# A change to a kernel

A Trainium2 kernel in raw Bass. Each change is traced through the code before it is run; then its result is given, and at the end why.

## The inputs

From the reference program:

~~~python
kernel_name = 'mk_cond_resid_d4_seqx_r2_c32cd9'
~~~

The reference program's inputs, by name, type and shape:

~~~text
x: float32 [2, 2048, 512]
cond_512: float32 [2, 256]
itok_BxS_0_999: int32 [2, 2048]
itok_BxS_0_4: int32 [2, 2048]
cond_64: float32 [2, 64]
fside_Bx32_0: float32 [2, 32]
mask_BxS_ik0: int32 [2, 2048]
L0_cond_k_aff_w: float32 [512, 256]
L0_cond_k_aff_b: float32 [512]
L0_cond_k_w: float32 [512, 512]
L0_cond_k_b: float32 [512]
L0_cond_o_aff_w: float32 [512, 256]
L0_cond_o_aff_b: float32 [512]
L0_cond_o_w: float32 [512, 512]
L0_cond_o_b: float32 [512]
L1_cond_W_dec: float32 [256, 15390]
L1_cond_b_dec: float32 [15390]
L1_cond_V: float32 [30, 512]
L2_cond_weight: float32 [512, 512]
L2_cond_bias: float32 [512]
L2_cond_affine_w: float32 [512, 256]
L2_cond_affine_b: float32 [512]
L3_cond_pw_g: float32 [500, 512]
L3_cond_pw_b: float32 [500, 512]
L3_cond_cp_g: float32 [5, 512]
L3_cond_cp_b: float32 [5, 512]
L3_cond_tm_g: float32 [5, 512]
L3_cond_tm_b: float32 [5, 512]
L3_cond_ms_g: float32 [3, 512]
L3_cond_ms_b: float32 [3, 512]
L3_cond_mem_W1: float32 [256, 512]
L3_cond_mem_b1: float32 [512]
L3_cond_mem_W2: float32 [512, 512]
L3_cond_mem_b2: float32 [512]
L3_cond_mem_g: float32 [512]
L3_cond_mem_be: float32 [512]
L3_cond_noi_W1: float32 [64, 512]
L3_cond_noi_b1: float32 [512]
L3_cond_noi_W2: float32 [512, 512]
L3_cond_noi_b2: float32 [512]
L3_cond_noi_g: float32 [512]
L3_cond_noi_be: float32 [512]
L3_cond_res_W1: float32 [32, 512]
L3_cond_res_b1: float32 [512]
L3_cond_res_W2: float32 [512, 512]
L3_cond_res_b2: float32 [512]
L3_cond_res_g: float32 [512]
L3_cond_res_be: float32 [512]
L3_cond_int_W1: float32 [3072, 512]
L3_cond_int_b1: float32 [512]
L3_cond_int_W2: float32 [512, 512]
L3_cond_int_b2: float32 [512]
L3_cond_int_g: float32 [512]
L3_cond_int_be: float32 [512]
L3_cond_aw: float32 [6]
~~~

## The kernel

This version passes the check below. Parts that the changes do not touch are left out, as marked.

~~~python
import numpy as np
import concourse.bass as bass
from concourse import mybir
from contextlib import ExitStack
F32 = mybir.dt.float32
F32R = mybir.dt.float32r
I32 = mybir.dt.int32
ALU = mybir.AluOpType
ACT = mybir.ActivationFunctionType
AX = mybir.AxisListType.X
B, N, F = 2, 2048, 512
P = 128
T = B * N // P
TB = N // P
C = F // P
H = 16
D = F // H
Q = P // D
PR = D // 2
S = 256
BIG = 2.0 ** 98
DEMOD_K, STYLE_O = range(2)
G = 4
WIDE = G * P
GROUPS = T // G
TABLE_BATCH, TABLE_COMP, TABLE_SCALE = 0, B, B + 5
TABLE = B + 5 + 3
LOW = 32
RANK = 30
MLPS = ("mem", "noi", "res")
MLP_ROWS = 3 * LOW
BLOCKS = ("h", "t", "m", "n", "r", "s")
def allocator(nc, ctx, sems):
    def sb(name, shape, dt=F32):
        return ctx.enter_context(nc.sbuf_tensor(name, shape, dt))
    def ps(name, shape):
        return ctx.enter_context(nc.psum_tensor(name, shape, F32))
    def sem(name):
        sems.append(nc.alloc_semaphore(name=name))
        return sems[-1]
    return sb, ps, sem
def staged(nc, stage, *args):
    sems = []
    stage(nc, sems, *args)
    nc.clear_and_free_semaphores(sems)
    nc.all_engine_barrier()
SOFTMAX = ("mx", "low", "e", "total", "rinv", "a", "at")
NORM = ("stats", "mean", "var", "rstd", "shift")
KEYS = ("scaled", "biased", "turned")
MIX = ("back", "styled", "turned")
def nth(links, link, k):
    return len(links) * (k - 1) + links.index(link) + 1
def later(t, n):
    return t >= n
def row(vector, partitions):
    return vector.rearrange("(a f) -> a f", a=1).to_broadcast((partitions, vector.shape[0]))
def styles_turned(nc, out, aff, cond):
    for i in range(C):
        for c in range(S // P):
            mm = nc.tensor.matmul(out[:, i, :], aff[:, c, i * P:(i + 1) * P], cond[:, c, :], start=c == 0, stop=c == S // P - 1)
    return mm
def square_sums(nc, out, wsq, stsq):
    for o in range(C):
        for c in range(C):
            mm = nc.tensor.matmul(out[:, o, :], wsq[:, c, o * P:(o + 1) * P], stsq[:, c, :], start=c == 0, stop=c == C - 1)
    return mm
def diagonals(nc, diag, ident, column):
    for c in range(C):
        last = nc.vector.tensor_scalar(diag[:, c, :], ident[:, :], column[:, c:c + 1], None, ALU.mult)
    return last
def raw_source(I, item):
    weight = I[item] if isinstance(item, str) else I["int_W1"][item * F:(item + 1) * F, :]
    return weight.rearrange("(c p) f -> p c f", p=P)
def flat(tile):
    return tile[:, :, :].rearrange("p c f -> p (c f)")
# ... lines 76 to 91 left out
    yield "first_end", 2
    yield "split", "t"
    yield "chunk", 2
    yield "chunk", 3
    yield "attend", T + 6
    if engine == "POOL":
        yield "refine", -2
    if engine == "ACT":
        yield "lift", 1
    yield "begin", 0
    if engine == "DVE":
        yield "lift", 1
    yield "attend", T + 7
    if engine == "ACT":
        yield "split", "s"
    yield "refine", -1
    if engine == "SP":
        yield "refine", 0
    if engine != "ACT":
        yield "split", "s"
    yield "split", "h"
    if engine != "SP":
        yield "refine", 0
    yield "split", "out"
    for s in range(1, T + 2):
        yield "refine", s
def run_order(engine, attend, prepare, split, refine, lift=None, low_rank=None, chunk=None, begin=None, first_end=None):
    for kind, s in order(engine):
        if kind == "attend":
            attend(s, lambda o, s=s: 0 <= s - o < T)
            prepare(s)
        elif kind == "split":
            split(s)
        elif kind == "refine":
            refine(s, lambda o, s=s: 0 <= s - o < T)
        elif kind == "lift" and lift:
            lift(s)
        elif kind == "low_rank" and low_rank:
            low_rank(s)
        elif kind == "chunk" and chunk:
            chunk(0, s)
        elif kind == "begin" and begin:
            begin()
        elif kind == "first_end" and first_end:
            first_end(0, s)
SPLITS = ("x", "t", "s", "h", "out")
def body(nc, sems, I, A, M, ident, cond, style_t, demod_t, wv, table_t, u_dram, a_dram, x1_dram, out):
    out_tiles = out.rearrange("(t p) f -> t p f", p=P)
    U_AT, ROUNDS = 5, -(-RANK // Q)
    U_END = U_AT + 2 * (ROUNDS - 1)
    O_AT = 2 * G
    FOLD_AT = T - 3
    SECOND = GROUPS // B
    gain_s = 1.0 / float(np.sqrt(S))
    raw = A["raw"]
    (wk_hi, wk_lo), (wo_hi, wo_lo) = A["W"]
    bc, mask_lr, mask_rr, bias_k, bias_o = A["bc"], A["mask_lr"], A["mask_rr"], A["bias_k"], A["bias_o"]
    x_in, xh, xl, kb, kt, k_diag, v, low_s, e, at, at_diag, om, oh, ol, xb = (
        A[n] for n in ("x_in", "xh", "xl", "kb", "kt", "k_diag", "v", "low", "e", "at", "at_diag", "om", "oh", "ol", "xb"))
    mx, total, rinv = A["mx"], A["total"], A["rinv"]
    cond_wide, u_row, u_got, u_t_room, v_rows, v_t, r_rows_room, a_buf, tab_part, fold = (
        A[n] for n in ("cond_wide", "u_row", "u_got", "u_t", "v_rows", "v_t", "r_rows", "a_buf", "tab_part", "fold"))
    u_t, r_rows = u_t_room[0:B * LOW, :], r_rows_room[0:B * LOW, :]
    aff, aff_bt, wsq, style2, stsq, vareps, minus_half, bias_t, last_w, last_b, last_u, last_m = (
        A[n] for n in ("aff2", "aff2_bt", "wsq2", "style2_t", "stsq2", "vareps2", "minus_half2", "bias2_t", "last_w", "last_b", "last_u", "last_m"))
    Wt, u_parts, v_parts, tab, tables = M["W"], M["u_parts"], M["v_parts"], M["tab"], M["tables"]
    scale2, bias2, bias1, codes, ids = (tables[n] for n in ("scale2", "bias2", "bias1", "codes", "ids"))
    half, xt, fh, fl, z, y, x3s, xn, h1, tt, ss, h, g_out, f2, o, path, comp, scal = (
        M[n] for n in ("half", "xt", "fh", "fl", "z", "y", "x3s", "xn", "h1", "tt", "ss", "h", "g_out", "f2", "o", "path", "comp", "scal"))
    out_raw, a_stage, b2, gain, shift, id_rows, one_hot, pid = (
        M[n] for n in ("out_raw", "a_stage", "b2", "gain", "shift", "id_rows", "one_hot", "pid"))
    stats, mean_var, var_eps, inverse, rstd, shift_n = (M[n] for n in ("stats", "mean_var", "var_eps", "inverse", "rstd", "shift_n"))
    hi, lo = M["hi"], M["lo"]
    ones = v_t[:, :, :, :].rearrange("p c b k -> p (c b k)")[:, 0:P]
    pick, select, sq_wide, row_sums = A["pick"], A["select"], A["sq_wide"], u_row
    affs = (wsq[:, 0:2, :], wsq[:, 2:4, :])
    aff_ob = om
    diag_k = (xb[2][:, :].rearrange("p (c q) -> p c q", c=C), v_rows[:, :].rearrange("p (c q) -> p c q", c=C))
    w_raw, w_sq = A["w_raw"], A["w_sq"]
    mlp_w1 = (raw[0][:, 0:2, :], raw[0][0:64, 2, :], raw[0][0:32, 3, :])
    mlp_w2 = raw[1:4]
    mlp_h1, mlp_h2, mlp_t = xb[0], xb[2], u_got[:, 0:C * MLP_ROWS].rearrange("p (c r) -> p c r", c=C)
    vec_b1, vec_b2, vec_g, vec_be = a_buf[0], a_buf[1], u_t_room, r_rows_room
    table_at = tab_part
    aff_kbt, stsq_ko, vareps_ko, half_ko = A["aff_kbt"], A["stsq_ko"], A["vareps_ko"], A["half_ko"]
    aw, aw_max, aw_low, aw_exp, aw_sum, aw_inv = (A[n] for n in ("aw", "aw_max", "aw_low", "aw_exp", "aw_sum", "aw_inv"))
    c64_wide, c32_wide = A["c64_wide"], A["c32_wide"]
    mlp_stats, mlp_mv, mlp_var, mlp_rstd = (A[n] for n in ("mlp_stats", "mlp_mv", "mlp_var", "mlp_rstd"))
    staged_raw = {"x": raw[0], "t": raw[1], "s": raw[2], "h": raw[3], "out": out_raw}
    block_of = {"t": 1, "s": 5, "h": 0}
    LN1, LN2, LN3 = range(3)
    names = ("x3", "t", "s", "h", "g")
    with ExitStack() as ctx:
        _, ps, sem = allocator(nc, ctx, sems)
        with ExitStack() as early:
            _, ps0, _ = allocator(nc, early, [])
            ps_k = ps0("ps_k", [P, F])
            ps_s = ps0("ps_s", [P, PR, D])
            ps_vt = ps0("ps_vt", [P, PR // Q, P])
            ps_v = ps0("ps_v", [P, PR, H, 2])
            ps_t = ps0("ps_t", [P, C, P])
            ps_o = ps0("ps_o", [P, F])
            ps_u = ps0("ps_u", [P, F])
            ps_x = ps0("ps_x", [P, F])
        ps_y = ps("ps_y", [P, WIDE])
        tp = [ps(f"tp{i}", [P, C, P]) for i in range(3)]
        ps_3 = ps("ps_3", [P, F])
        ps_4 = ps("ps_4", [P, F])
        ps_z = ps("ps_z", [P, WIDE])
        ps_v2 = ps("ps_v2", [P, WIDE])
        ps_tab = ps_u
        ps_first = ps_x[:, 0:C * B].rearrange("p (c b) -> p c b", c=C)
        ps_pairs = ps_x[:, 0:2 * C * B].rearrange("p (c j b) -> p c j b", c=C, j=2)
        ps_h = ps_u
        ps_h_t = ps_o[:, 0:C * MLP_ROWS].rearrange("p (c r) -> p c r", c=C)
        ps_rows_t = ps_o[:, 0:C * MLP_ROWS].rearrange("p (c r) -> p c r", c=C)
        ps_diag = (ps_o[:, :], ps_t[:, :, :].rearrange("p c q -> p (c q)"))
        ps_style_o = (ps_t[:, :, :].rearrange("p c q -> p (c q)"), ps_v[:, :, :, :].rearrange("p a h c -> p (a h c)"))
        x3_turned = tp[0][:, :, :].rearrange("p c q -> p (c q)")
        ps_style = ps_x[:, 0:C * B].rearrange("p (c b) -> p c b", c=C)
        ps_last = ps_x[0:B * LOW, C * B:C * B + B]
        ps_turned = ps_x[:, 0:C * B * LOW].rearrange("p (c k) -> p c k", c=C)
        ps_v_t = ps_x[:, 0:C * LOW].rearrange("p (c k) -> p c k", c=C)
        ps_demod = ps_x[:, 0:C * B].rearrange("p (c b) -> p c b", c=C)
        ps_bias = ps_x[:, C * B:3 * C * B].rearrange("p (n c b) -> p n c b", n=2, c=C)
        style_k_in = sem("style_k_in")
        aff_o_in = sem("aff_o_in")
        wk_in = [sem(f"wk_in{c}") for c in range(C)]
        wo_in = sem("wo_in")
        mlp1_in = sem("mlp1_in")
        mlp2_in = sem("mlp2_in")
        vec_in = sem("vec_in")
        ones_ready = sem("ones_ready")
        select_ready = sem("select_ready")
        square_ready = [sem(f"square_ready{j}") for j in range(2)]
        demod_ready = sem("demod_ko_ready")
        diag_ready = sem("diag_k_ready")
        wide_mm = sem("wide_mm")
        demod_bc_ready = sem("demod_bc_ready")
        style_o_mm = sem("style_o_mm")
        style_bc_ready = sem("style_bc_ready")
        wsplit_hi = [sem(f"wsplit_hi{j}") for j in range(2)]
        wsplit_lo = [sem(f"wsplit_lo{j}") for j in range(2)]
        rows_turned = sem("table_rows_turned")
        table_ready = sem("table_t_ready")
        aw_step = sem("aw_step")
        consts_in = sem("consts_in")
        bias_in = sem("attn_bias_in")
        mask_ready = sem("mask_ready")
# ... lines 241 to 342 left out
        def has_o(s):
            return 0 <= s - O_AT < T
        def u_round(s):
            r, odd = divmod(s - U_AT, 2)
            return r, not odd and 0 <= r < ROUNDS
        def ranks(r):
            return [(g, Q * r + g) for g in range(Q) if Q * r + g < RANK]
        def dec(r, g):
            return raw[2 * (r % 2) + g // 2][:, 2 * (g % 2):2 * (g % 2) + 2, :]
        def front(s):
            g, k = (s + 5) // G, (s + 5) % G
            return g, k, g < GROUPS
        @block.sync
        def _(sp):
# ... lines 357 to 461 left out
                    sp.wait_ge(x_sum_ready, 3)
                    sp.wait_ge(tab_used, 4)
                    sp.dma_start(raw[1][:, :, :], raw_source(I, 1)).then_inc(raw_in[1], 16)
                if FOLD_AT <= s < FOLD_AT + C:
                    n = s - FOLD_AT
                    sp.wait_ge(a_sum_ready, 2 * n + 1)
                    sp.dma_start(a_dram[:, n, :], a_buf[1][:, :]).then_inc(a_stored[n % 2], 16)
                if s == T + 2:
                    sp.dma_start(raw[3][:, :, :], raw_source(I, 0)).then_inc(raw_in[3], 16)
                if s == T + 4:
                    sp.wait_ge(mix_step, nth(MIX, "turned", T))
                    sp.wait_ge(mix_step, nth(MIX, "styled", T))
                    sp.wait_ge(scores_done, T)
                    sp.dma_start(out_raw[:, :, :], raw_source(I, "int_W2")).then_inc(out_raw_in, 16)
                    sp.wait_ge(mixed, T)
                    sp.dma_start(shift[:, :], row(I["int_be"], P)).then_inc(tables_in, 16)
            def split(n):
                if n == "s":
                    for p in range(3):
                        count = len(range(p, T, 3))
                        if p == (T - 1) % 3:
                            sp.wait_ge(x1_ready, T)
                            sp.dma_start(x1_dram[GROUPS - 1, :, C - 1, :], xb[p][:, :]).then_inc(x1_stored[p], 16)
                    sp.wait_ge(o_done, T)
                    for tile, src in ((b2, "int_b2"), (gain, "int_g")):
                        sp.dma_start(tile[:, :], row(I[src], P)).then_inc(tables_in, 16)
            def load(g):
                if later(g, 2):
                    sp.wait_ge(turned["x3"], G * (g - 1))
                    sp.wait_ge(lo_ready["x3"], G * (g - 1))
                else:
                    sp.wait_ge(mixed, T)
                sp.dma_start(xt[g % 2][:, :, :], x1_dram[g]).then_inc(x1_in[g % 2], 16)
            def refine(s, has):
                g, k, ahead = front(s)
                f = s - 2
                if has(0):
                    if later(s, 1):
                        sp.wait_ge(hot_ready, s)
                    sp.dma_start(id_rows[:, :], I["id_rows"][s]).then_inc(rows_in, 16)
                if k == 3 and g + 1 < GROUPS:
                    if g + 1 == GROUPS - 1:
                        for p in range(3):
                            sp.wait_ge(x1_stored[p], 16 * len(range(p, T, 3)))
                    load(g + 1)
                if has(2):
                    sp.wait_ge(o_ready, f + 1)
                    sp.dma_start(out_tiles[f], o[:, :]).then_inc(stored, 16)
                if k == 3 and g + 1 == SECOND:
                    for c in range(2):
                        sp.wait_ge(a_stored[c], 16 * 2)
                        sp.dma_start(a_stage[c][:, :], a_dram[:, c, :]).then_inc(a_back[c], 16)
                if k == 0 and g == SECOND:
                    for c in range(2, C):
                        sp.wait_ge(a_lo_ready, C + c - 1)
                        sp.dma_start(a_stage[c % 2][:, :], a_dram[:, c, :]).then_inc(a_back[c % 2], 16)
            run_order("SP", attend, prepare, split, refine)
            sp.wait_ge(stored, 16 * T)
        def product(out_ps, a, w, first=True, last=True):
            terms = [(x, w_, c) for c in range(C) for x, w_ in ((hi[a], w[0]), (hi[a], w[1]), (lo[a], w[0]))]
            for n, (x, w_, c) in enumerate(terms):
                mm = nc.tensor.matmul(out_ps[:, :], x[:, c, :], w_[:, c, :], start=first and n == 0, stop=last and n == len(terms) - 1)
            return mm
        def product_turned(out_ps, at_, w, x_hi, x_lo):
            terms = [(x, w_, c) for c in range(C) for x, w_ in ((x_hi, w[0]), (x_hi, w[1]), (x_lo, w[0]))]
            for n, (x, w_, c) in enumerate(terms):
                mm = nc.tensor.matmul(out_ps[:, :], w_[:, c, at_], x[:, c], start=n == 0, stop=n == len(terms) - 1)
            return mm
        def turn(src, bank):
            for c in range(C):
                mm = nc.tensor.transpose(bank[:, c, :], src[:, c * P:(c + 1) * P], ident[:, :])
            return mm
        @block.tensor
        def _(pe):
            pe.wait_ge(style_k_in, 16 * 3)
            styles_turned(nc, ps_first, affs[0], cond).then_inc(style_step, 1)
            def row_sum(wsq_):
                for c in range(C):
                    mm = nc.tensor.matmul(ps_x[LOW * c:LOW * c + LOW, :], sq_wide[:, c, :], wsq_[:, c, :], start=True, stop=True)
                return mm
            def column_sum():
                for c in range(C):
                    mm = nc.tensor.matmul(ps_first[:, c, :], row_sums[:, c * P:(c + 1) * P], pick[:, 0:B], start=True, stop=True)
                return mm
            def attend(s, has):
                if has(2):
                    t, p = s - 2, s % 2
                    pe.wait_ge(k_step, nth(KEYS, "turned", t + 1))
                    if later(t, 1):
                        pe.wait_ge(v_ready, t)
                    else:
                        pe.wait_ge(mask_ready, 2)
                        pe.wait_ge(diag_zero, 3)
                    for m in range(PR // Q):
                        mm = nc.tensor.transpose(ps_vt[:, m, :], kt[p][:, Q * m:Q * m + Q, :].rearrange("p g h -> p (g h)"), ident[:, :])
                    mm.then_inc(v_turned, 1)
                    pe.wait_ge(k_diag_ready, t + 1)
                    if later(t, 1):
                        pe.wait_ge(softmax_step, nth(SOFTMAX, "low", t))
                    nc.tensor.matmul(ps_s[:, :, :], mask_lr[:, :], mask_rr[:, :], start=True, stop=False, skip_group_check=True)
                    for j in range(PR):
                        m, g = divmod(j, Q)
                        mm = nc.tensor.matmul(ps_s[D * g:D * g + D, Q * m:Q * m + Q, :], kt[p][:, j, :], k_diag[p][:, j, :, :],
                                              start=False, stop=True, skip_group_check=True)
                    mm.then_inc(scores_done, 1)
                if has(3):
                    t, p = s - 3, (s + 1) % 2
                    pe.wait_ge(at_diag_ready, t + 1)
                    pe.wait_ge(v_ready, t + 1)
                    if later(t, 1):
                        pe.wait_ge(mix_step, nth(MIX, "back", t))
                    else:
                        pe.wait_ge(style_bc_ready, B)
                    for j in range(PR):
                        m, q = divmod(j, Q)
                        mm = nc.tensor.matmul(ps_v[D * q:D * q + D, Q * m:Q * m + Q, :, :], v[p][:, m, D * q:D * q + D], at_diag[:, j, :, :],
                                              start=True, stop=True)
                    mm.then_inc(mixed, 1)
                if has(0):
                    pe.wait_ge(xl_ready, s + 1)
                    if later(s, 1):
                        pe.wait_ge(k_step, nth(KEYS, "scaled", s))
                    else:
                        pe.wait_ge(wsplit_lo[0], C)
                    terms = [(x, w_, c) for c in range(C) for x, w_ in ((xh, wk_hi), (xh, wk_lo), (xl, wk_hi))]
                    for n, (x, w_, c) in enumerate(terms):
                        mm = nc.tensor.matmul(ps_k[:, :], x[:, c, :], w_[:, c, :], start=n == 0, stop=n == len(terms) - 1)
                    mm.then_inc(k_done, 1)
                if has_o(s):
                    n = s - O_AT
                    g, fo = divmod(n, G)
                    pe.wait_ge(ol_ready, G * (g + 1))
                    if later(n, 1):
                        pe.wait_ge(x1_ready, n)
                    else:
                        pe.wait_ge(wsplit_lo[1], C)
                        pe.wait_ge(table_ready, 6)
                    product_turned(ps_o, slice(fo * P, (fo + 1) * P), (wo_hi, wo_lo), oh[g % 2], ol[g % 2]).then_inc(o_done, 1)
                r, due = u_round(s)
                if due:
                    pe.wait_ge(dec_in[r % 2], 16 * sum(len(ranks(i)) for i in range(r % 2, r + 1, 2)))
                    if later(r, 1):
                        pe.wait_ge(u_row_ready, r)
                    else:
                        pe.wait_ge(mlp_step, 7)
                    for c in range(S // P):
                        for g, k in ranks(r):
                            mm = nc.tensor.matmul(ps_u[D * g:D * g + D, :], cond_wide[:, c, :], dec(r, g)[:, c, :],
                                                  start=c == 0, stop=c == S // P - 1)
                    mm.then_inc(dec_used, 1)
                if has(4):
                    t = s - 4
                    pe.wait_ge(mix_step, nth(MIX, "styled", t + 1))
                    if later(t, 1):
                        pe.wait_ge(ol_ready, t)
                    else:
                        pe.wait_ge(style_bc_ready, B)
                    for c in range(C):
                        mm = nc.tensor.transpose(ps_t[:, c, :], om[:, c * P:(c + 1) * P], ident[:, :])
                    mm.then_inc(mix_step, 1)
            def table_product(item, n):
                held = raw[{2: 0, 3: 1, 0: 2, 4: 1, 5: 2, 1: 1}[item]]
                for c in range(C):
                    mm = nc.tensor.matmul(ps_tab[LOW * c:LOW * c + TABLE, :], table_t[:, item, c, :], held[:, c, :],
                                          start=n == 0, stop=n == 5)
                mm.then_inc(tab_used, 1)
            def fold_products(c):
                if later(c, 1):
                    pe.wait_ge(a_sum_ready, 2 * c)
                else:
                    pe.wait_ge(const_ready, 2)
                    pe.wait_ge(part_ready, 1)
                for half in range(2):
                    cols = slice(half * F // 2, (half + 1) * F // 2)
                    for b, bank in enumerate((ps_x, ps_u)):
                        low = slice(b * LOW, (b + 1) * LOW)
                        mm = nc.tensor.matmul(bank[:, cols], u_t[low, c * P:(c + 1) * P], r_rows[low, cols], start=True, stop=True)
                        if half == 1:
                            mm.then_inc(a_mm, 1)
            def turn_rows(src, out_ps):
                for c in range(C):
                    mm = nc.tensor.transpose(out_ps[:, c, :], src[0:MLP_ROWS, c * P:(c + 1) * P], ident[0:MLP_ROWS, 0:MLP_ROWS])
                return mm
            def prepare(s):
                if s == -1:
                    pe.wait_ge(style_step, 3)
                    pe.wait_ge(square_ready[0], C)
                    row_sum(w_sq[0]).then_inc(squares_step, 1)
                    pe.wait_ge(consts_in, 16 * 4)
                    pe.wait_ge(squares_step, 2)
                    column_sum().then_inc(squares_step, 1)
                if s == 0:
                    pe.wait_ge(diag_ready, 1)
                    nc.tensor.matmul(ps_diag[0], ones, diag_k[0], start=True, stop=True).then_inc(wide_mm, 1)
                    pe.wait_ge(mlp1_in, 16 * 5)
                    pe.wait_ge(cond_wide_ready, 1)
                    for c in range(S // P):
                        nc.tensor.matmul(ps_h[0:LOW, :], cond_wide[:, c, :], mlp_w1[0][:, c, :], start=c == 0, stop=c == S // P - 1)
                    nc.tensor.matmul(ps_h[LOW:2 * LOW, :], c64_wide[:, :], mlp_w1[1], start=True, stop=True)
                    nc.tensor.matmul(ps_h[2 * LOW:MLP_ROWS, :], c32_wide[:, :], mlp_w1[2], start=True, stop=True).then_inc(mlp_step, 1)
                    pe.wait_ge(diag_ready, 2)
                    nc.tensor.matmul(ps_diag[1], ones, diag_k[1], start=True, stop=True).then_inc(wide_mm, 1)
                if s == 1:
                    pe.wait_ge(aff_o_in, 16 * 3)
                    pe.wait_ge(squares_step, 4)
                    for j, weight in enumerate((affs[1], aff)):
                        for c in range(S // P):
                            at_row = LOW * (j * S // P + c)
                            mm = nc.tensor.matmul(ps_x[at_row:at_row + LOW, :], cond_wide[:, c, :], weight[:, c, :], start=True, stop=True)
                    mm.then_inc(style_step, 1)
                    pe.wait_ge(mlp_step, 3)
                    pe.wait_ge(demod_bc_ready, 1)
                    turn_rows(mlp_h1, ps_h_t).then_inc(mlp_step, 1)
                if s == 2:
                    pe.wait_ge(style_step, 5)
                    pe.wait_ge(select_ready, B)
                    pe.wait_ge(demod_bc_ready, B)
                    for b in range(B):
                        nc.tensor.matmul(ps_style_o[b], select[:, b, :], row_sums[:, :], start=True, stop=True).then_inc(style_o_mm, 1)
                    for c in range(C):
                        mm = nc.tensor.matmul(ps_pairs[:, c, :, :], row_sums[:, c * P:(c + 1) * P], pick[:, B:3 * B], start=True, stop=True)
                    mm.then_inc(style_step, 1)
                    pe.wait_ge(mlp_step, 5)
                    pe.wait_ge(mlp2_in, 16 * 3)
                    for c in range(C):
                        for j in range(3):
                            mm = nc.tensor.matmul(ps_h[LOW * j:LOW * j + LOW, :], mlp_t[:, c, LOW * j:LOW * j + LOW], mlp_w2[j][:, c, :],
                                                  start=c == 0, stop=c == C - 1)
                    mm.then_inc(mlp_step, 1)
                if s == 3:
                    pe.wait_ge(style_step, 9)
                    pe.wait_ge(square_ready[1], C)
                    row_sum(w_sq[1]).then_inc(squares_step, 1)
                    pe.wait_ge(wo_in, 16 * 2)
                    turn_rows(table_at, ps_rows_t).then_inc(rows_turned, 1)
                if s == 5:
                    pe.wait_ge(squares_step, 6)
                    column_sum().then_inc(squares_step, 1)
                if s == 6:
                    pe.wait_ge(mlp_step, 14)
                    pe.wait_ge(table_ready, 3)
                    turn_rows(mlp_h2, ps_rows_t).then_inc(rows_turned, 1)
                if s == 7:
                    pe.wait_ge(small_in, 16 * 8)
                    pe.wait_ge(squares_step, 8)
                    for c in range(S // P):
                        mm = nc.tensor.matmul(ps_last, last_w[:, c, :, :], cond[:, c, :], start=c == 0, stop=c == S // P - 1)
                    mm.then_inc(style_mm, 1)
                if s == 9:
                    pe.wait_ge(low_rows_in, 16 * 6)
                    pe.wait_ge(style_ready, 1)
                    for c in range(C):
                        mm = nc.tensor.transpose(ps_v_t[:, c, :], v_rows[0:LOW, c * P:(c + 1) * P], ident[0:LOW, 0:LOW])
                    mm.then_inc(v_step, 1)
                if s == 18:
                    pe.wait_ge(raw_in[3], 16)
                    pe.wait_ge(v_step, 3)
                    for c in range(C):
                        half = slice(B * LOW * (c % 2), B * LOW * (c % 2 + 1))
                        mm = nc.tensor.matmul(ps_x[half, :], v_t[:, c, :, :], raw[3][:, c, :], start=c < 2, stop=c >= 2)
                    mm.then_inc(r_step, 1)
                if s == 20:
                    pe.wait_ge(raw_in[0], 16)
# ... lines 725 to 744 left out
                if s == 26:
# ... lines 746 to 749 left out
                    for c in range(C):
                        nc.tensor.matmul(ps_bias[:, 0, c, :], v_rows[0:LOW, c * P:(c + 1) * P], last_u[0:LOW, :], start=True, stop=True)
                    for c in range(C):
                        mm = nc.tensor.matmul(ps_bias[:, 1, c, :], r_rows[:, c * P:(c + 1) * P], last_m[:, :], start=True, stop=True)
                    mm.then_inc(bias_mm, 1)
                if FOLD_AT <= s < FOLD_AT + C:
# ... lines 756 to 759 left out
                if s == FOLD_AT + C:
                    pe.wait_ge(part_ready, 1)
                    pe.wait_ge(tab_row_in, 16)
                    pe.wait_ge(a_sum_ready, 2 * C)
                    nc.tensor.matmul(ps_x[0:TABLE, :], fold[:, :], tab_part[:, :], start=True, stop=True).then_inc(fold_step, 1)
            def split(n):
                pass
            def chunk(g, fo):
# ... lines 768 to 773 left out
                else:
                    pe.wait_ge(fold_step, 3)
                    pe.wait_ge(v_split, 2)
                nc.tensor.matmul(ps_v2[:, :], v_parts[:, cols], z[:, :], start=True, stop=True).then_inc(v_done, 1)
                if fo == 0 and g == SECOND:
                    pe.wait_ge(a_lo_ready, 2 * C)
# ... lines 780 to 815 left out
            def begin():
                turn_x3(0)
            def refine(s, has):
# ... lines 819 to 873 left out
                if has(0):
# ... lines 875 to 879 left out
                    if c == 0:
                        pe.wait_ge(fold_step, 3)
                    nc.tensor.matmul(ps_3[:, :], one_hot[:, :], tab[:, :], start=False, stop=True).then_inc(l3_done, 1)
            run_order("PE", attend, prepare, split, refine, None, low_rank, chunk, begin)
        @block.scalar
        def _(act):
            def split_high(j, c):
                nc.scalar.activation((wk_hi, wo_hi)[j][:, c, :], w_raw[j][:, c, :], ACT.Copy).then_inc(wsplit_hi[j], 1)
# ... lines 888 to 890 left out
            def diagonal(dst, src):
                for q in range(Q):
                    g = slice(D * q, D * q + D)
                    last = nc.scalar.activation(dst[g, :, q, :], src[g, :, :], ACT.Copy)
                return last
# ... lines 896 to 941 left out
            def prepare(s):
                r, due = u_round(s if s == U_END else s - 1)
                if due and s <= U_END:
                    act.wait_ge(dec_used, r + 1)
                    if later(r, 1):
                        act.wait_ge(u_stored, 16 * Q * r)
                    else:
                        act.wait_ge(squares_step, 7)
                    nc.scalar.activation(u_row[:, :], ps_u[:, :], ACT.Copy).then_inc(u_row_ready, 1)
                if s == -1:
                    act.wait_ge(squares_step, 1)
                    nc.scalar.activation(row_sums[:, :], ps_x[:, :], ACT.Copy).then_inc(squares_step, 1)
                if s == 1:
                    act.wait_ge(style_step, 4)
                    act.wait_ge(squares_step, 3)
                    nc.scalar.activation(row_sums[:, :], ps_x[:, :], ACT.Copy).then_inc(style_step, 1)
                if s == 4:
                    act.wait_ge(squares_step, 5)
                    nc.scalar.activation(row_sums[:, :], ps_x[:, :], ACT.Copy).then_inc(squares_step, 1)
                if s == 0:
                    for b in range(B):
                        act.wait_ge(wide_mm, b + 1)
                        nc.scalar.activation(bc[:, DEMOD_K, b, :], ps_diag[b], ACT.Copy).then_inc(demod_bc_ready, 1)
                        if b == 0:
                            act.wait_ge(mlp_step, 2)
                            nc.scalar.activation(mlp_h1[0:MLP_ROWS, :], mlp_h1[0:MLP_ROWS, :], ACT.Silu).then_inc(mlp_step, 1)
                    act.wait_ge(aw_step, 2)
                    nc.scalar.activation(aw_exp[:, :], aw_low[:, :], ACT.Exp).then_inc(aw_step, 1)
                if 2 <= s < 2 + C:
                    act.wait_ge(wo_in, 16 * 2)
                    split_high(1, s - 2)
                if s == 19:
                    act.wait_ge(r_step, 1)
                    nc.scalar.activation(r_rows[:, :], ps_x[0:B * LOW, :], ACT.Copy).then_inc(r_step, 1)
                if s == 25:
                    act.wait_ge(demod2_step, 1)
                    act.wait_ge(u_stored, 16 * RANK)
                    nc.scalar.activation(row_sums[:, :], ps_x[:, :], ACT.Copy).then_inc(demod2_step, 1)
                if s == 28:
                    act.wait_ge(u_step, 1)
                    act.wait_ge(tab_used, 6)
                    nc.scalar.activation(tab_part[:, :], ps_tab[:, :], ACT.Copy).then_inc(part_ready, 1)
                if FOLD_AT < s <= FOLD_AT + C:
                    c = s - FOLD_AT - 1
                    act.wait_ge(a_sum_ready, 2 * (c + 1))
                    nc.scalar.activation(Wt["2"][0][:, c, :], a_buf[0][:, :], ACT.Copy).then_inc(a_hi_ready, 1)
            def split(n):
# ... lines 989 to 1006 left out
                else:
                    act.wait_ge(out_raw_in, 16)
                    act.wait_ge(w_lo_ready, 4)
                    nc.scalar.activation(w[:, :, :], out_raw[:, :, :], ACT.Copy).then_inc(w_hi_ready, 1)
            def high(n, t, bank, used, count):
                act.wait_ge(turned[n], t + 1)
                if count > 0:
                    act.wait_ge(used, count)
                else:
                    act.wait_ge(o_done, T)
                nc.scalar.activation(hi[n][:, :, :], bank[:, :, :], ACT.Copy).then_inc(hi_ready[n], 1)
            def normalize(k, t, dst, src):
                act.wait_ge(norm_step[k], nth(NORM, "shift", t + 1) + (k == LN3 and t == T - 1))
                nc.scalar.activation(dst, src, ACT.Identity, bias=shift_n[:, k:k + 1], scale=rstd[:, k:k + 1]).then_inc(applied[k], 1)
            def second_high(j):
                act.wait_ge(a_back[j % 2], 16 * (j // 2 + 1))
                nc.scalar.activation(Wt["2"][0][:, j, :], a_stage[j % 2][:, :], ACT.Copy).then_inc(a_hi_ready, 1)
# ... lines 1024 to 1033 left out
            def lift(g):
                act.wait_ge(x1_in[g % 2], 16 * (g // 2 + 1))
                if later(g, 1):
                    act.wait_ge(l2_done, C * g)
                else:
                    act.wait_ge(k_done, T)
                nc.scalar.activation(fh[:, :, :], xt[g % 2][:, :, :], ACT.Copy).then_inc(x1_hi_ready, 1)
                if g == SECOND:
                    second_high(0)
                    second_high(1)
            def low_rank(g):
                if g == SECOND:
                    second_high(2)
                    second_high(3)
                act.wait_ge(u_done, g + 1)
                if later(g, 1):
                    act.wait_ge(v_done, C * g)
                else:
                    act.wait_ge(v_split, 2)
                    act.wait_ge(bias_mm, 1)
                nc.scalar.activation(z[:, :], ps_z[:, :], ACT.Copy).then_inc(z_hi_ready, 1)
            def begin():
                act.wait_ge(x3_ready, C)
                act.wait_ge(a_stored[0], 16 * 2)
                act.wait_ge(a_stored[1], 16 * 2)
                nc.scalar.activation(hi["x3"][:, :, :], xt[0][:, :, 0:P], ACT.Copy).then_inc(hi_ready["x3"], 1)
                act.wait_ge(k_done, T)
                normalize(LN1, 0, xn[:, :], x3_turned)
            def refine(s, has):
                g, k, ahead = front(s)
                b, c, d, f = s + 1, s, s - 1, s - 2
                if b == 0:
                    low_rank(g)
                if has(1):
                    act.wait_ge(l3_done, d + 1)
                    if later(d, 1):
                        act.wait_ge(turned["g"], d)
                    else:
                        act.wait_ge(w_lo_ready, 5)
                    nc.scalar.activation(g_out[:, :], ps_3[:, :], ACT.Silu).then_inc(g_ready, 1)
                if has(0):
                    high("t", c, tp[1], l3_done, c)
                if has(2):
                    normalize(LN3, f, f2[:, :], f2[:, :])
                if has(-1) and b > 0:
                    act.wait_ge(h1_ready, b)
                    act.wait_ge(t_ready, b)
                    act.wait_ge(s_ready, b)
                    normalize(LN1, b, xn[:, :], x3_turned)
                if ahead and k >= 1:
                    layer2_out(g, k - 1)
                if has(1):
                    high("g", d, tp[2], l4_done, d)
                if has(0):
                    high("s", c, tp[1], l3_done, c)
                if d == T - 1:
                    act.wait_ge(norm_step[LN3], nth(NORM, "var", T) + 1)
                    nc.scalar.activation(rstd[:, LN3:LN3 + 1], inverse[:, :], ACT.Sqrt).then_inc(norm_step[LN3], 1)
                if ahead and k == 0 and g >= 2:
                    lift(g)
                if has(-1):
                    act.wait_ge(h1b_ready, b + 1)
                    normalize(LN2, b, h1[:, :], h1[:, :])
                if ahead and k == 3:
                    layer2_out(g, 3)
                if has(0):
                    high("h", c, tp[0], l3t_done, c + 1)
                if has(-1) and b > 0:
                    q, i = divmod(b, G)
                    act.wait_ge(l3x_done, b)
                    nc.scalar.activation(hi["x3"][:, :, :], xt[q % 2][:, :, i * P:(i + 1) * P], ACT.Copy).then_inc(hi_ready["x3"], 1)
                if ahead and k == 0 and b > 0:
                    low_rank(g)
            run_order("ACT", attend, prepare, split, refine, lift, low_rank, layer2_out, begin)
        @block.vector
        def _(dve):
            nc.vector.memset(half_ko[:, :, :, :], -0.5)
            nc.vector.memset(minus_half[:, :, :], -0.5)
            nc.vector.memset(half[:, :], -0.5)
            nc.vector.memset(ones, 1.0).then_inc(ones_ready, 1)
            for d in k_diag:
                nc.vector.memset(d[:, :, :, :], 0.0).then_inc(diag_zero, 1)
            dve.wait_ge(pads_zero, 1)
            dve.wait_ge(style_k_in, 16 * 3)
            nc.vector.tensor_copy(cond_wide[:, :, 0:B], cond[:, :, :]).then_inc(cond_wide_ready, 1)
            def style_of(j, sums, step):
                dve.wait_ge(style_step, step)
                nc.vector.tensor_tensor(style_t[:, j, :, :], sums, aff_kbt[:, j, :].unsqueeze(2).to_broadcast((P, C, B)),
                                        ALU.add).then_inc(style_step, 1)
                dve.wait_ge(style_step, step + 1)
                nc.vector.tensor_tensor(sq_wide[:, :, 0:B], style_t[:, j, :, :], style_t[:, j, :, :], ALU.mult).then_inc(style_step, 1)
            def split_low(j, c):
                dve.wait_ge(wsplit_hi[j], c + 1)
                nc.vector.tensor_tensor((wk_lo, wo_lo)[j][:, c, :], w_raw[j][:, c, :], (wk_hi, wo_hi)[j][:, c, :].bitcast(F32),
                                        ALU.subtract).then_inc(wsplit_lo[j], 1)
            split_low(0, 0)
            split_low(0, 1)
            style_of(0, ps_first, 1)
            dve.wait_ge(wk_in[C - 1], 16)
            nc.vector.tensor_tensor(w_sq[0][:, C - 1, :], w_raw[0][:, C - 1, :], w_raw[0][:, C - 1, :], ALU.mult).then_inc(square_ready[0], 1)
            split_low(0, 2)
            split_low(0, 3)
            def low_o(t):
                g, j = divmod(t, G)
                dve.wait_ge(oh_ready, t + 1)
                nc.vector.tensor_tensor(ol[g % 2][:, :, j, :], ps_t[:, :, :], oh[g % 2][:, :, j, :].bitcast(F32), ALU.subtract).then_inc(ol_ready, 1)
            def attend(s, has):
                if has(5) and s != T + 4:
                    low_o(s - 5)
                if has(2):
                    t = s - 2
                    dve.wait_ge(scores_done, t + 1)
                    if later(t, 1):
                        dve.wait_ge(softmax_step, nth(SOFTMAX, "low", t))
                    nc.vector.reduce_max(mx[:, :], ps_s[:, :, :], axis=AX).then_inc(softmax_step, 1)
                    dve.wait_ge(softmax_step, nth(SOFTMAX, "mx", t + 1))
                    if later(t, 1):
                        dve.wait_ge(softmax_step, nth(SOFTMAX, "e", t))
                    nc.vector.tensor_tensor(low_s[:, :, :], ps_s[:, :, :], mx[:, :].unsqueeze(2).to_broadcast((P, PR, D)),
                                            ALU.subtract).then_inc(softmax_step, 1)
                if s == T + 1:
                    lift(0)
                if has(2):
                    t = s - 2
                    dve.wait_ge(softmax_step, nth(SOFTMAX, "e", t + 1))
                    if later(t, 1):
                        dve.wait_ge(softmax_step, nth(SOFTMAX, "rinv", t))
                    nc.vector.reduce_sum(total[:, :], e[:, :, :], axis=AX).then_inc(softmax_step, 1)
                    dve.wait_ge(softmax_step, nth(SOFTMAX, "total", t + 1))
                    if later(t, 1):
                        dve.wait_ge(softmax_step, nth(SOFTMAX, "a", t))
                    nc.vector.reciprocal(rinv[:, :], total[:, :]).then_inc(softmax_step, 1)
                if has(0):
                    dve.wait_ge(k_done, s + 1)
                    if later(s, 1):
                        dve.wait_ge(k_step, nth(KEYS, "turned", s))
                    if s % TB == 0:
                        dve.wait_ge(demod_bc_ready, s // TB + 1)
                    nc.vector.tensor_tensor(kb[:, :], ps_k[:, :], bc[:, DEMOD_K, s // TB, :], ALU.mult).then_inc(k_step, 1)
                if has(2):
                    t = s - 2
                    dve.wait_ge(softmax_step, nth(SOFTMAX, "a", t + 1))
                    if later(t, 1):
                        dve.wait_ge(at_diag_ready, t)
                    nc.vector.transpose(at[:, :, :], e[:, :, :]).then_inc(softmax_step, 1)
                if has(0):
                    dve.wait_ge(k_step, nth(KEYS, "biased", s + 1))
                    if later(s, 2):
                        dve.wait_ge(scores_done, s - 1)
                    nc.vector.transpose(kt[s % 2][:, :, :].rearrange("p a (h c) -> p h a c", c=2),
                                        kb[:, :].rearrange("p (h a c) -> p h a c", h=H, c=2)).then_inc(k_step, 1)
                if has_o(s):
                    n = s - O_AT
                    g, fo = divmod(n, G)
# ... lines 1188 to 1190 left out
                    if n == 0:
                        dve.wait_ge(demod_ready, 3)
                    nc.vector.scalar_tensor_tensor(xb[n % 3][:, :], ps_o[:, :], demod_t[:, 1, fo, b:b + 1], xb[n % 3][:, :],
                                                   ALU.mult, ALU.add).then_inc(x1_ready, 1)
                if has(-1):
# ... lines 1196 to 1207 left out
            def fold_low(c):
                dve.wait_ge(a_hi_ready, c + 1)
                nc.vector.tensor_tensor(Wt["2"][1][:, c, :], a_buf[0][:, :], Wt["2"][0][:, c, :].bitcast(F32),
                                        ALU.subtract).then_inc(a_lo_ready, 1)
# ... lines 1212 to 1220 left out
            def table_rows_t(n):
                dve.wait_ge(rows_turned, n + 1)
                if n == 0:
                    dve.wait_ge(aw_step, 6)
                for j, item in enumerate(((0, 1, 5), (2, 3, 4))[n]):
                    nc.vector.tensor_scalar(table_t[:, item, :, :], ps_rows_t[:, :, LOW * j:LOW * j + TABLE], wv[:, item:item + 1], None,
                                            ALU.mult).then_inc(table_ready, 1)
            def prepare(s):
# ... lines 1229 to 1238 left out
                if s == 0:
                    dve.wait_ge(ones_ready, 1)
                    for b in range(B):
                        nc.vector.tensor_scalar(select[:, b, :], ones, pick[:, B + b:B + b + 1], None, ALU.mult).then_inc(select_ready, 1)
                    dve.wait_ge(mlp_step, 1)
                    dve.wait_ge(vec_in, 16 * 6)
# ... lines 1245 to 1299 left out
                if s == 10:
                    dve.wait_ge(v_step, 1)
                    for b in range(B):
                        nc.vector.tensor_tensor(v_t[:, :, b, :], ps_v_t, style2[:, :, b].unsqueeze(2).to_broadcast((P, C, LOW)),
                                                ALU.mult).then_inc(v_step, 1)
                if s == 11:
# ... lines 1306 to 1358 left out
            def split(n):
                count = SPLITS.index(n) + 1
                dve.wait_ge(w_hi_ready, count)
                w_hi, w_lo = Wt[n]
                if n == "h":
# ... lines 1364 to 1370 left out
                else:
                    nc.vector.tensor_tensor(flat(w_lo), flat(staged_raw[n]), flat(w_hi).bitcast(F32), ALU.subtract).then_inc(w_lo_ready, 1)
            def low(n, t, bank):
                dve.wait_ge(hi_ready[n], t + 1)
                nc.vector.tensor_tensor(lo[n][:, :, :], bank[:, :, :], hi[n][:, :, :].bitcast(F32), ALU.subtract).then_inc(lo_ready[n], 1)
            def moments(k, t, src):
                if later(t, 1):
# ... lines 1378 to 1387 left out
            def shifts(k, t):
                dve.wait_ge(norm_step[k], nth(NORM, "rstd", t + 1) + (k == LN3 and t == T - 1))
                if later(t, 1):
                    dve.wait_ge(applied[k], t)
                nc.vector.tensor_scalar(shift_n[:, k:k + 1], mean_var[:, k, 0:1], rstd[:, k:k + 1], -1.0, ALU.mult, ALU.mult).then_inc(norm_step[k], 1)
            def layer1_end(g, fo):
                n, b = C * g + fo, g // SECOND
                dve.wait_ge(v_done, n + 1)
                if n == 0:
                    dve.wait_ge(const_ready, 4)
                nc.vector.scalar_tensor_tensor(xt[g % 2][:, fo, :], ps_v2[:, :], bias1[:, fo, b:b + 1], xt[g % 2][:, fo, :],
                                               ALU.add, ALU.add).then_inc(x2_ready, 1)
            def second_low(j):
                dve.wait_ge(a_hi_ready, C + j + 1)
                nc.vector.tensor_tensor(Wt["2"][1][:, j, :], a_stage[j % 2][:, :], Wt["2"][0][:, j, :].bitcast(F32),
                                        ALU.subtract).then_inc(a_lo_ready, 1)
            def layer2_end(g, fo):
                n = C * g + fo
                dve.wait_ge(y_ready, n + 1)
                nc.vector.tensor_scalar(y[:, :], y[:, :], 256.0, -256.0, ALU.min, ALU.max).then_inc(yc_ready, 1)
                dve.wait_ge(yc_ready, n + 1)
                dve.wait_ge(x2_ready, n + 1)
                nc.vector.tensor_tensor(xt[g % 2][:, fo, :], y[:, :], xt[g % 2][:, fo, :], ALU.add).then_inc(x3_ready, 1)
            def lift(g):
                dve.wait_ge(x1_hi_ready, g + 1)
                nc.vector.tensor_tensor(fl[:, :, :], xt[g % 2][:, :, :], fh[:, :, :].bitcast(F32), ALU.subtract).then_inc(x1_lo_ready, 1)
                if g == SECOND:
                    second_low(0)
                    second_low(1)
            def low_rank(g):
                if g == SECOND:
                    second_low(2)
                    second_low(3)
                dve.wait_ge(z_hi_ready, g + 1)
                nc.vector.tensor_tensor(z[32:64, :], ps_z[32:64, :], z[32:64, :].bitcast(F32), ALU.subtract).then_inc(z_ready, 1)
            def layer_ends(g, fo):
                if fo != 2:
                    layer1_end(g, fo)
                layer2_end(g, fo)
            def x3_low(b):
                q, i = divmod(b, G)
                dve.wait_ge(hi_ready["x3"], b + 1)
                nc.vector.tensor_tensor(lo["x3"][:, :, :], xt[q % 2][:, :, i * P:(i + 1) * P], hi["x3"][:, :, :].bitcast(F32),
                                        ALU.subtract).then_inc(lo_ready["x3"], 1)
# ... lines 1432 to 1445 left out
            def begin():
                first_norm(0)
                x3_low(0)
# ... lines 1449 to 1542 left out
            def prepare(s):
                if s == -1:
                    pool.wait_ge(squares_step, 4)
                    for b in range(B):
                        nc.gpsimd.tensor_tensor(demod_t[:, 0, :, b:b + 1], vareps_ko[:, 0, :, b:b + 1], half_ko[:, 0, :, b:b + 1],
                                                ALU.pow).then_inc(demod_ready, 1)
                if s in (1, 2):
                    pool.wait_ge(wo_in, 16 * 2)
                    for c in range(2 * (s - 1), 2 * (s - 1) + 2):
                        nc.gpsimd.tensor_tensor(w_sq[1][:, c, :], w_raw[1][:, c, :], w_raw[1][:, c, :], ALU.mult).then_inc(square_ready[1], 1)
                if s == 2:
                    pool.wait_ge(mlp_step, 10)
                    nc.gpsimd.tensor_tensor(mlp_rstd[0:MLP_ROWS, :], mlp_var[0:MLP_ROWS, :], half[0:MLP_ROWS, :], ALU.pow).then_inc(mlp_step, 1)
                if s == 3:
                    nc.gpsimd.memset(last_w[:, :, :, :], 0.0).then_inc(pads_zero, 1)
                    nc.gpsimd.memset(last_b[:, :], 0.0).then_inc(pads_zero, 1)
                    nc.gpsimd.memset(last_m[:, :], 0.0).then_inc(pads_zero, 1)
                if s == 6:
                    pool.wait_ge(squares_step, 8)
                    nc.gpsimd.tensor_tensor(demod_t[:, 1, :, :], vareps_ko[:, 1, :, :], half_ko[:, 1, :, :], ALU.pow).then_inc(demod_ready, 1)
                if s == 5:
                    pool.wait_ge(wide_mm, B)
                    nc.gpsimd.memset(v_rows[:, :], 0.0).then_inc(pads_zero, 1)
                    pool.wait_ge(rows_turned, 1)
                    nc.gpsimd.memset(tab_part[:, :], 0.0).then_inc(pads_zero, 1)
                if s == 9:
                    pool.wait_ge(mlp_step, 6)
                    nc.gpsimd.memset(u_got[:, :], 0.0).then_inc(pads_zero, 1)
                    nc.gpsimd.memset(tab[:, :].bitcast(F32), 0.0)
                if s == 20:
                    pool.wait_ge(raw_in[3], 16)
                    nc.gpsimd.tensor_tensor(wsq[:, :, :], raw[3][:, :, :], raw[3][:, :, :], ALU.mult).then_inc(wsq_ready, 1)
                if s == 27:
                    pool.wait_ge(demod2_step, 4)
                    nc.gpsimd.tensor_tensor(scale2[:, :, :], vareps[:, :, :], minus_half[:, :, :], ALU.pow).then_inc(demod2_step, 1)
            def split(n):
                pass
            def power(k, t):
                pool.wait_ge(norm_step[k], nth(NORM, "var", t + 1))
                if later(t, 1):
                    pool.wait_ge(norm_step[k], nth(NORM, "shift", t))
                    pool.wait_ge(applied[k], t)
                nc.gpsimd.tensor_tensor(rstd[:, k:k + 1], var_eps[:, k:k + 1], half[:, :], ALU.pow).then_inc(norm_step[k], 1)
# ... lines 1586 to 1645 left out
def program(nc, I, out):
    x1_dram = nc.dram_tensor("x1_dram", (GROUPS, P, C, WIDE), F32, kind="Internal").ap()
    u_dram = nc.dram_tensor("u_dram", (RANK, B, F), F32, kind="Internal").ap()
    a_dram = nc.dram_tensor("a_dram", (P, C, F), F32, kind="Internal").ap()
    with ExitStack() as ctx:
# ... lines 1651 to 1659 left out
        A, M = {}, {}
# ... lines 1661 to 1681 left out
        with ExitStack() as first:
# ... lines 1683 to 1695 left out
            A["a_buf"] = [sb1(f"a_buf{i}", [P, F]) for i in range(2)]
            A["v_t"] = sb1("v_t", [P, C, B, LOW])
            A["x_in"] = [sb1(f"x_in{i}", [P, C, P]) for i in range(2)]
            A["xh"] = sb1("xh", [P, C, P], F32R)
# ... lines 1700 to 1761 left out
def kernel(x, cond_512, itok_BxS_0_999, itok_BxS_0_4, cond_64, fside_Bx32_0, mask_BxS_ik0, **w):
# ... lines 1763 to 1766 left out
    columns = np.tile(sign, F // P)
# ... lines 1768 to 1771 left out
    for at in (0, LOW):
        for first, count, what in ((TABLE_BATCH, B, batch), (TABLE_COMP, 5, comps), (TABLE_SCALE, 3, scales)):
            id_rows[:, at + first:at + first + count, :] = what[:, None, :]
            codes[at + first:at + first + count, 0] = np.arange(count)
    table_rows = np.zeros((MLP_ROWS, F), np.float32)
    for at, block, name in ((TABLE_COMP, 0, "cp_b"), (TABLE_COMP, 1, "tm_b"), (TABLE_SCALE, 2, "ms_b")):
# ... lines 1778 to 1793 left out
    arrays = {
# ... lines 1795 to 1822 left out
        "ident": np.eye(P, dtype=np.float32),
        "mask_l": np.stack([np.ones(P, np.float32), sign]),
        "mask_r": np.stack([np.full(F, -BIG, np.float32), (BIG * columns).astype(np.float32)]),
    }
# ... lines 1827 to 1831 left out
    I = {k: nc.dram_tensor(f"in_{k}", a.shape, mybir.dt.from_np(a.dtype), kind="ExternalInput").ap() for k, a in arrays.items()}
    out = nc.dram_tensor("out", (B * N, F), F32, kind="ExternalOutput").ap()
# ... lines 1834 to 1837 left out
~~~

## The check

Each version is built for the chip and then run in the instruction-level simulator with its race detector on. The run must end, and the outputs must be finite and agree with the reference within bounds. A version can fail by a data race, a semaphore race, a deadlock, NaN or inf, wrong values, a read of memory that it has not written, or a refusal by the build. The simulator fills memory that was never written with NaN and refuses most reads of bytes that still belong to an earlier tile.

## Change 1, to the kernel above

~~~diff
--- before.py
+++ after.py
@@ -163,6 +163,7 @@
     stats, mean_var, var_eps, inverse, rstd, shift_n = (M[n] for n in ("stats", "mean_var", "var_eps", "inverse", "rstd", "shift_n"))
     hi, lo = M["hi"], M["lo"]
     ones = v_t[:, :, :, :].rearrange("p c b k -> p (c b k)")[:, 0:P]
+    all_ones = v_t[:, :, :, :].rearrange("p c b k -> p (c b k)")
     pick, select, sq_wide, row_sums = A["pick"], A["select"], A["sq_wide"], u_row
     affs = (wsq[:, 0:2, :], wsq[:, 2:4, :])
     aff_ob = om
@@ -533,6 +534,11 @@
             return mm
         @block.tensor
         def _(pe):
+            def keep_busy(bank, count):
+                for i in range(count):
+                    nc.tensor.matmul(bank[:, 0:2 * P], ones, all_ones, start=True, stop=True)
+            pe.wait_ge(ones_ready, 1)
+            keep_busy(ps_o, 5)
             pe.wait_ge(style_k_in, 16 * 3)
             styles_turned(nc, ps_first, affs[0], cond).then_inc(style_step, 1)
             def row_sum(wsq_):
@@ -644,9 +650,11 @@
                 return mm
             def prepare(s):
                 if s == -1:
+                    keep_busy(ps_o, 4)
                     pe.wait_ge(style_step, 3)
                     pe.wait_ge(square_ready[0], C)
                     row_sum(w_sq[0]).then_inc(squares_step, 1)
+                    keep_busy(ps_o, 1)
                     pe.wait_ge(consts_in, 16 * 4)
                     pe.wait_ge(squares_step, 2)
                     column_sum().then_inc(squares_step, 1)
@@ -1110,7 +1118,7 @@
             nc.vector.memset(half_ko[:, :, :, :], -0.5)
             nc.vector.memset(minus_half[:, :, :], -0.5)
             nc.vector.memset(half[:, :], -0.5)
-            nc.vector.memset(ones, 1.0).then_inc(ones_ready, 1)
+            nc.vector.memset(all_ones, 1.0).then_inc(ones_ready, 1)
             for d in k_diag:
                 nc.vector.memset(d[:, :, :, :], 0.0).then_inc(diag_zero, 1)
             dve.wait_ge(pads_zero, 1)
~~~

### Trace

1. Hunks in order.
 - `body`: new name `all_ones`, the flat view of all of `v_t`; `ones` is its columns 0:P.
 - Tensor block, start: defines `keep_busy`, adds `pe.wait_ge(ones_ready, 1)` and five matmuls into `ps_o[:, 0:256]`.
 - Tensor `prepare(-1)`: four more matmuls before the `style_step` wait and one after `row_sum`.
 - Vector block: the memset of `ones` becomes a memset of `all_ones`, same increment of `ones_ready`.

2. Shapes. `A["v_t"] = sb1("v_t", [P, C, B, LOW])` gives 4·2·32 = 256 columns per partition, so `all_ones` is [128, 256] and `ones` is [128, 128]. `bank[:, 0:2 * P]` is [128, 256]. Contraction is 128, output rows 128, output columns 256: 1 KiB of a 2 KiB bank. `ps_o` is [P, F] in F32, one whole bank. The operands sit in SBUF and the output in PSUM. The passing `nc.tensor.matmul(ps_diag[0], ones, diag_k[0], ...)` has `ones` as the stationary operand too. Each new matmul is its own group with start and stop both true, so nothing accumulates onto unwritten PSUM. The operands are legal.

3. Are all 256 columns written before PE reads them? The only producer needed is `nc.vector.memset(all_ones, 1.0).then_inc(ones_ready, 1)`, which covers the view exactly. PE waits for `ones_ready` at 1 before the first `keep_busy`. Had the memset stayed at `ones`, columns 128:256 would be NaN in the moving operand; the last hunk prevents that.

4. Can that wait hang? On DVE the memset follows three memsets with no wait before any of them; `dve.wait_ge(pads_zero, 1)` comes after. The increment therefore arrives without anything from PE. `ones_ready` goes 0 to 1 once in the printed code, and DVE's own `dve.wait_ge(ones_ready, 1)` in `prepare(0)` still sees 1. No second increment can confuse either wait.

5. Who else touches `ps_o` while the ten matmuls run? The early PSUM tensors are `ps_k, ps_s, ps_vt, ps_v, ps_t, ps_o, ps_u, ps_x`, one 2 KiB bank each, eight in all. The later `ps_4` takes the sixth place again, but its work belongs to the refine phase. The first printed reader of `ps_o` is ACT through `ps_diag[0]`, after `act.wait_ge(wide_mm, 1)`. That increment sits on a PE matmul in `prepare(0)`, issued after all ten. The Trainium skill's PSUM page states that matmuls start and complete in program order, so the ten have landed by then, and the `ps_diag[0]` matmul overwrites all 512 columns with start true.

6. Does the last `keep_busy` collide with ACT? After `row_sum(...).then_inc(squares_step, 1)`, ACT copies `ps_x` to `row_sums` while PE writes `ps_o`. These are two banks, so the collision rule of that page is not met. The four earlier ones may overlap DVE reading `ps_first`, which lies in `ps_x`: again another bank. `product_turned(ps_o, ...)` starts only at s = 8, and `turn_rows` into `ps_o` waits for `demod_bc_ready`.

7. Is a later overwrite of `v_t` ordered behind the new reads? Its printed next writer is DVE at s = 10, behind `dve.wait_ge(v_step, 1)`. PE raises `v_step` in its `prepare(9)`, many instructions after the last `keep_busy`, and in-order completion carries all ten reads. Columns 128:256 have the same writer (`v_t[:, :, b, :]` spans both halves of the flat view), so the larger read needs no other wait. The s = 10 pair of tensor_tensor writes, b = 0 and 1, cover all 256 columns before `v_t` is used at s = 18, so the ones leave no residue.

8. Does any changed semaphore count move? The added matmuls carry no `then_inc`. `squares_step` still goes to 1 at `row_sum`, 2 at ACT's copy, 3 at `column_sum`. `style_step` is untouched. `prepare(-1)` runs once if `order` yields attend(-1) once; those lines are partly left out, as are parts of `program` and of DVE `prepare`, so an unseen user of columns 128:256 cannot be ruled out or assumed.

9. Weighing. The riskiest new access is the moving operand `all_ones` at the first `keep_busy`; the widened memset and `pe.wait_ge(ones_ready, 1)` close it. The `ps_o` writes are closed by PE order and `wide_mm`. Results stay unread and finite (128.0), so values should not change. The forecast is a pass.

Verdict before the run: it passes the check (chance of passing: 94 in 100).

### Result

The version passed the check. It also gave the right result on a Trainium2 chip.

## Why change 1 passed

A near version read memory that it had not written, or went out of bounds:

~~~text
RuntimeError: Attempt to read data for sbuf tensor v_t (id: 87) accessed memory that's partially uninitialized
~~~

From that version to this one:

~~~diff
--- before.py
+++ after.py
@@ -1119,5 +1119,5 @@
             nc.vector.memset(minus_half[:, :, :], -0.5)
             nc.vector.memset(half[:, :], -0.5)
-            nc.vector.memset(ones, 1.0).then_inc(ones_ready, 1)
+            nc.vector.memset(all_ones, 1.0).then_inc(ones_ready, 1)
             for d in k_diag:
                 nc.vector.memset(d[:, :, :, :], 0.0).then_inc(diag_zero, 1)
~~~

The change depends most on the moving operand. `nc.tensor.matmul(bank[:, 0:2 * P], ones, all_ones, start=True, stop=True)` reads all of `v_t`, which is C·B·LOW = 4·2·32 = 256 columns, while `ones` is only columns 0 to 127.

The line that keeps it right is `nc.vector.memset(all_ones, 1.0).then_inc(ones_ready, 1)`. PE meets `pe.wait_ge(ones_ready, 1)` before the first `keep_busy`, so every byte read has been written.

The near version differs in that one line. Its `nc.vector.memset(ones, 1.0)` fills half of the tensor and raises the same semaphore, so the wait passes and columns 128 to 255 are unwritten. The message names `v_t` as "partially uninitialized", which matches a half-filled operand; it does not name the instruction, but the `keep_busy` matmul is the only printed reader of those columns before the writes at s = 10. The rule comes from the message: every byte that a plain matmul such as this one reads must have been written.

The output side holds because the results in `ps_o` are not read: the matmul into `ps_diag[0]`, later on PE, overwrites the whole bank and raises `wide_mm`, which ACT waits for before it reads the bank. The Trainium skill's PSUM page states that matmuls complete in program order.

The trace in hindsight. The forecast was right, and step 3 decided it: the widened memset covers the view, and the trace foresaw the partial write that the near version made. The doubt in step 8 about `order` and unseen users of columns 128 to 255 is settled for this run by the pass. Steps 5, 7 and 8 leaned partly on left-out lines; step 5 dismissed `ps_4`, whose uses are not printed, and step 7 assumed no unseen reader or writer before s = 10.

To carry over. When an added instruction reads a wider view of a tensor than the passing code did, check that the write behind its semaphore covers the whole wider view, since the semaphore count is the same for a partial write.
